# A change to a kernel

A Trainium2 kernel in raw Bass. Each change is traced through the code before it is run; then its result is given, and at the end why.

## The inputs

The reference program's inputs, by name, type and shape:

~~~text
L0_attn_hidden: float32 [8, 512, 128]
L0_attn_Wq: float32 [128, 128]
L0_attn_Wk: float32 [128, 128]
L0_attn_Wv: float32 [128, 128]
L0_attn_conv_q: float32 [128, 4]
L0_attn_conv_k: float32 [128, 4]
L0_attn_conv_v: float32 [128, 4]
L0_attn_Wb: float32 [16, 128]
L0_attn_Wa: float32 [16, 128]
L0_attn_A_log: float32 [16]
L0_attn_dt_bias: float32 [16]
L0_attn_Wg: float32 [128, 128]
L0_attn_norm_w: float32 [8]
L0_attn_Wo: float32 [128, 128]
L0_ffn_w_router: float32 [128, 8]
L0_ffn_w_up: float32 [7, 128, 512]
L0_ffn_w_gate: float32 [7, 128, 512]
L0_ffn_w_down: float32 [7, 512, 128]
L0_ffn_ws_up: float32 [128, 512]
L0_ffn_ws_gate: float32 [128, 512]
L0_ffn_ws_down: float32 [512, 128]
L1_attn_Wq: float32 [128, 128]
L1_attn_bq: float32 [128]
L1_attn_Wk: float32 [128, 128]
L1_attn_bk: float32 [128]
L1_attn_Wv: float32 [128, 128]
L1_attn_bv: float32 [128]
L1_attn_Wo: float32 [128, 128]
L1_attn_bo: float32 [128]
L1_attn_nrope_freq: float32 [1]
L1_ffn_W_r: float32 [128, 128]
L1_ffn_W_k: float32 [128, 128]
L1_ffn_W_v: float32 [128, 128]
L1_ffn_mu_r: float32 [128]
L1_ffn_mu_k: float32 [128]
~~~

## The kernel

This version passes the check below. Parts that the changes do not touch are left out, as marked.

~~~python
from contextlib import ExitStack
import numpy as np
import concourse.bass as bass
from concourse import mybir
F32 = mybir.dt.float32
I32 = mybir.dt.int32
ALU = mybir.AluOpType
ACT = mybir.ActivationFunctionType
AX_X = mybir.AxisListType.X
P = 128
BANK = 512
class Core:
    def __init__(self, nc, ctx):
        self.nc, self.ctx, self.sems = nc, ctx, []
    def sb(self, name, shape, dt=F32, ctx=None):
        return (ctx or self.ctx).enter_context(self.nc.sbuf_tensor(name, shape, dt))
    def sem(self, name):
        self.sems.append(self.nc.alloc_semaphore(name))
        return self.sems[-1]
    def end_layer_part(self):
        self.nc.clear_and_free_semaphores(self.sems)
        self.nc.all_engine_barrier()
        self.sems = []
def bc(ap, axis, n):
    shape = list(ap.shape)
    shape.insert(axis, n)
    return ap.unsqueeze(axis).to_broadcast(shape)
def delta_in(core, g, din):
    nc, B, T = core.nc, g.B, g.T
    TB = T // P
# ... lines 31 to 37 stand in the diff
        sb = lambda n, s, dt=F32: core.sb(n, s, dt, ctx)
        w_rows = sb("A_w_rows", [P, 5, P])
        wba_rows = sb("A_wba_rows", [P, P])
        conv = sb("A_conv", [P, 3, KC])
        taps = sb("A_taps", [P, KC, P])
        wT = sb("A_wT", [P, 4 + KC, P])
        wbaT = sb("A_wbaT", [P, P])
        stats = sb("A_stats", [P, g.NT, 6])
        mv = sb("A_mv", [P, g.NT, 2])
        rstd = sb("A_rstd", [P, g.NT])
# ... lines 48 to 70 stand in the diff
                def load_x(b):
                    sp.dma_start(x[:, b * TB:(b + 1) * TB, :],
                                 x_rows_dram[:, b * TB:(b + 1) * TB, :]).then_inc(s_x[b], 16)
                load_x(0)
                for i, n in enumerate(("Wq", "Wk", "Wv", "Wg", "Wo")):
                    sp.dma_start(w_rows[:, i, :], din["L0_attn_" + n]).then_inc(s_w, 16)
                sp.wait_ge(s_zero, 1)
                sp.dma_start(wba_rows[0:g.NH, :], din["L0_attn_Wb"]).then_inc(s_w, 16)
                sp.dma_start(wba_rows[g.NH:NB2, :], din["L0_attn_Wa"]).then_inc(s_w, 16)
                for i, n in enumerate("qkv"):
                    sp.dma_start(conv[:, i, :], din["L0_attn_conv_" + n]).then_inc(s_w, 16)
                for b in range(1, B):
                    load_x(b)
                for dst, n, times in ((g.norm_w, "norm_w", g.NH), (g.A_log, "A_log", B), (g.dt_bias, "dt_bias", B)):
                    sp.dma_start(dst[:, :], bc(din["L0_attn_" + n], 0, times)).then_inc(s_small, 16)
                for b in range(B):
                    rows = slice(b * g.NH, (b + 1) * g.NH)
# ... lines 88 to 100 stand in the diff
            def _(pool):
                nc.gpsimd.memset(wba_rows[:, :], 0.0).then_inc(s_zero, 1)
                nc.gpsimd.memset(g.ident[:, :], 0.0).then_inc(s_pad, 1)
                pool.wait_ge(s_pad, 1)
                nc.gpsimd.affine_select(out=g.ident[:, :], in_=g.ident[:, :], compare_op=ALU.not_equal,
                                        fill=1.0, base=0, pattern=[[-1, P]],
                                        channel_multiplier=1).then_inc(s_id, 1)
                nc.gpsimd.memset(xnT[:, :, 0:KC - 1], 0.0).then_inc(s_pad, 1)
                for t in range(0, g.NT, 2):
                    if t % (g.NT // 2) == 0:
                        pool.wait_ge(s_rstd, t // (g.NT // 2) + 1)
                    nc.gpsimd.tensor_scalar(xn[:, t, :], x[:, t, :], mv[:, t, 0:1], rstd[:, t:t + 1],
                                            ALU.subtract, ALU.mult).then_inc(s_xnp, 1)
            @block.vector
            def _(dve):
                v = nc.vector
                def statistics(h):
                    for t in range(h * g.NT // 2, (h + 1) * g.NT // 2):
                        if t % TB == 0:
                            dve.wait_ge(s_x[t // TB], 16)
                        v.bn_stats(stats[:, t, :], x[:, t, :]).then_inc(s_st, 1)
                        if t % TB > 0:
                            dve.wait_ge(s_st, t)
                            v.bn_aggr(mv[:, t - 1, :], stats[:, t - 1, :]).then_inc(s_mv, 1)
                        if t % TB == TB - 1:
                            dve.wait_ge(s_st, t + 1)
                            v.bn_aggr(mv[:, t, :], stats[:, t, :]).then_inc(s_mv, 1)
                def normalize(h):
                    sl = slice(h * g.NT // 2, (h + 1) * g.NT // 2)
                    dve.wait_ge(s_std, h + 1)
                    v.reciprocal(rstd[:, sl], rstd[:, sl]).then_inc(s_rstd, 1)
                    dve.wait_ge(s_rstd, h + 1)
                    for t in range(sl.start + 1, sl.stop, 2):
                        v.tensor_scalar(xn[:, t, :], x[:, t, :], mv[:, t, 0:1], rstd[:, t:t + 1],
                                        ALU.subtract, ALU.mult).then_inc(s_xnv, 1)
                statistics(0)
                dve.wait_ge(s_w, 16 * 10)
                for j in range(KC):
                    v.tensor_scalar(taps[:, j, :], w_rows[:, 2, :], conv[:, 2, j:j + 1], None, ALU.mult).then_inc(s_tap, 1)
                normalize(0)
                statistics(1)
                dve.wait_ge(s_wtr, 1)
                v.tensor_copy(wT[:, 0:4, :], bank(2)).then_inc(s_wev, 1)
                dve.wait_ge(s_wtr, 2)
                v.tensor_copy(wT[:, 4:, :], bank(3)).then_inc(s_wev, 1)
                dve.wait_ge(s_wtr, 3)
                v.tensor_copy(g.woT[:, :], bank(4)[:, 0:P]).then_inc(s_wev, 1)
                v.tensor_copy(wbaT[:, :], bank(4)[:, P:2 * P]).then_inc(s_wev, 1)
                normalize(1)
                for b in range(B):
                    outputs = range(2 if folded(b) else 3)
                    for step in range(1, KC):
                        j = KC - 1 - step
                        for i in outputs:
                            c = convs_before(b) + i
                            if step == 1:
# ... lines 157 to 165 stand in the diff
                def std(h):
                    sl = slice(h * g.NT // 2, (h + 1) * g.NT // 2)
# ... lines 168 to 216 stand in the diff
                pe.wait_ge(s_id, 1)
                pe.wait_ge(s_w, 16 * 10)
                for i in range(4):
                    tr = nc.tensor.transpose(bank(2)[:, i * P:(i + 1) * P], w_rows[:, i, :], g.ident[:, :])
                tr.then_inc(s_wtr, 1)
                pe.wait_ge(s_tap, KC)
                for j in range(KC):
                    tr = nc.tensor.transpose(bank(3)[:, j * P:(j + 1) * P], taps[:, j, :], g.ident[:, :])
# ... lines 225 to 260 stand in the diff
    def __call__(self, ins):
        ins.then_inc(self.sem, 1)
        self.n += 1
        self.eng.wait_ge(self.sem, self.n)
def delta_rule(core, g):
    nc, T, D = core.nc, g.T, g.D
    bank = g.bank
    C = 4
    N = T // C
    NB = 16
    M = N // NB
    TC = NB * C
    RP = NB // 2
    SR = 3 * NB
    NP = C * C
    W_OF = [C - d for d in range(C)]
    PREP = 6 + 2 * C
    STEPS = PREP + 2 * C
    PLACE_AT = [PREP // 2 + 2 + i for i in range(C)]
    qk_at = [NB * sum(W_OF[:d]) for d in range(C)]
    kk_at = [None] + [NB * (sum(W_OF) + sum(W_OF[1:d])) for d in range(1, C)]
    with ExitStack() as ctx:
        sb = lambda n, s, dt=F32: core.sb(n, s, dt, ctx)
        kd = sb("B_kd", [P, 2, D, NB, C])
        W = sb("B_W", [P, 2, NB, C, D])
        U = sb("B_U", [P, 2, NB, C, D])
        V = sb("B_V", [P, 2, NB, C, D])
        S = sb("B_S", [P, SR, D, D])
        QK = sb("B_QK", [P, M, NB * NP])
        T2 = sb("B_T2", [P, NB, C - 2])
        T3 = sb("B_T3", [P, 3, NB])
        TW, TU = sb("B_TW", [P, NB, C, C]), sb("B_TU", [P, NB, C, C])
        P1 = sb("B_P1", [P, 2 * RP, C, D, D + 1])
        P2 = sb("B_P2", [P, 2, D * D, C + 1])
        PQ = sb("B_PQ", [P, D, NB * NP])
        XP = sb("B_XP", [P, C * (C + 1) // 2, 2 * D, NB])
        OT = sb("B_OT", [P, 2, D + C, C, NB, D])
        Gam = sb("B_Gam", [P, N])
        kdc, qgc, nbg = sb("B_kdc", [P, N, C]), sb("B_qgc", [P, N, C]), sb("B_nbg", [P, N, C])
        rq, rk = sb("B_rq", [P, T]), sb("B_rk", [P, T])
        ms = rq
        early = OT[:, :, :, :, :, :].rearrange("p a x i n v -> p (a x i n v)")
        E = early[:, 0:C * T].rearrange("p (e t) -> p e t", e=C)
        G = early[:, C * T:2 * C * T].rearrange("p (e t) -> p e t", e=C)
        a_ex, a_s, a_s2, a_p = (early[:, (2 * C + i) * T:(2 * C + i + 1) * T] for i in range(4))
        sqq = early[:, 0:D * T].rearrange("p (d t) -> p d t", d=D)
        sqk = P1[:, :, :, :, :].rearrange("p n i v x -> p (n i v x)")[:, 0:D * T].rearrange("p (d t) -> p d t", d=D)
        zabs = a_p
        cfs = early[:, (2 * C + 4) * T - T:(2 * C + 4) * T]
        (s_dve, s_sq, s_ss, s_z, s_ee, s_ea, s_G, s_E, s_rt, s_sig, s_cf) = (core.sem("B_" + n) for n in (
            "dve", "squares", "norms", "z", "exp_z", "exp_A", "G", "E", "roots", "beta", "coefficients"))
        (s_p1, s_r1, s_p2, s_r2, s_dec, s_ur) = (core.sem("B_" + n) for n in (
            "P1", "R1", "P2", "R2", "decayed", "u_in_ring"))
        (s_pq, s_pqs, s_qk, s_kd, s_prep, s_xp, s_xs, s_w, s_u) = (core.sem("B_" + n) for n in (
            "pq", "pq_summed", "qk", "kd", "prep", "x_products", "x_summed", "w_placed", "u_placed"))
        (s_qg, s_op, s_os, s_oe, s_osq, s_ms, s_rms, s_o, s_pool) = (core.sem("B_" + n) for n in (
            "qg", "o_products", "o_summed", "o_placed", "o_squared", "ms", "rms", "o", "pool"))
        blocks = lambda ap: ap.rearrange("p d (n c) -> p d n c", c=C)
        q4, k4, v4, E4, G4 = (blocks(a) for a in (g.q[:, :, :], g.k, g.v[:, :, :], E, G))
        b3, rq3, rk3 = (a[:, :].rearrange("p (n c) -> p n c", c=C) for a in (g.beta, rq, rk))
        osq = g.q[:, :, :]
        def pairs(ap, at, w):
            return ap[:, at:at + NB * w].rearrange("p (n i) -> p n i", i=w)
        def chunk_pairs(ap, at, w):
            return ap[:, :, at:at + NB * w].rearrange("p m (n i) -> p m n i", i=w)
        with nc.Block() as block:
            @block.tensor
            def _(pe):
                for i in range(2):
                    for d in range(D):
                        if d == 0:
                            pe.wait_ge(s_sq, 2 * i + 1)
                        if d == D // 2:
                            pe.wait_ge(s_sq, 2 * i + 2)
                        mm = nc.tensor.matmul(bank(6 + i), g.ident[:, :], (sqq, sqk)[i][:, d, :],
                                              start=(d == 0), stop=(d == D - 1))
                    mm.then_inc(s_ss, 1)
                def sum_pairs(m):
                    pe.wait_ge(s_pq, m + 1)
                    if m >= 2:
                        pe.wait_ge(s_qk, m - 1)
                    for d in range(D):
                        mm = nc.tensor.matmul(bank(m % 2)[:, 0:NB * NP], g.ident[:, :], PQ[:, d, :],
                                              start=(d == 0), stop=(d == D - 1))
                    mm.then_inc(s_pqs, 1)
                def sum_x(m, i):
# ... lines 347 to 351 left out
                    for j in range(i + 1):
                        mm = nc.tensor.matmul(bank(2 + n % 2)[:, 0:2 * D * NB], g.ident[:, :],
                                              XP[:, i * (i + 1) // 2 + j, :, :].rearrange("p x n -> p (x n)"),
                                              start=(j == 0), stop=(j == i))
                    mm.then_inc(s_xs, 1)
                def sum_o(m):
# ... lines 358 to 360 left out
                    for x in range(D + C):
                        i0 = max(x - D, 0)
                        mm = nc.tensor.matmul(bank(4 + m % 2)[:, i0 * NB * D:], g.ident[:, :],
                                              OT[:, m % 2, x, i0:, :, :].rearrange("p i n v -> p (i n v)"),
                                              start=(x == 0), stop=(x == D + C - 1))
                    mm.then_inc(s_os, 1)
# ... lines 367 to 434 left out
            def _(act):
# ... lines 436 to 451 left out
                def place_x(m, i):
# ... lines 453 to 458 left out
                    nc.scalar.copy(W[:, m % 2, :, i, :], src[:, :, 0:D]).then_inc(s_w, 1)
                    nc.scalar.copy(U[:, m % 2, :, i, :], src[:, :, D:]).then_inc(s_u, 1)
                def u_to_ring(h):
# ... lines 462 to 466 left out
                    nc.scalar.copy(P1[:, n0:n0 + RP, :, :, D].rearrange("p n i v -> p (n i v)"),
                                   U[:, m % 2, n0:n0 + RP, :, :].rearrange("p n i v -> p (n i v)")).then_inc(s_ur, 1)
                def decay(n):
                    act.wait_ge(s_r2, n + 1)
                    nc.scalar.activation(P2[:, n % 2, :, C], S[:, n % SR, :, :].rearrange("p k v -> p (k v)"),
                                         ACT.Copy, scale=Gam[:, n:n + 1]).then_inc(s_dec, 1)
                def place_o(m):
# ... lines 474 to 476 left out
                    for i in range(C):
                        nc.scalar.copy(blocks(g.o[:, :, :])[:, :, m * NB:(m + 1) * NB, i],
# ... lines 479 to 502 left out
            def _(dve):
# ... lines 504 to 556 left out
                v.nop().then_inc(s_cf, 1)
                def wait_prep(m, step):
                    dve.wait_ge(s_prep, m * PREP + min(step, PREP))
                def prep(m, step):
# ... lines 561 to 563 left out
                    if step > 0:
                        wait_prep(m, step)
                    if step == 0:
# ... lines 567 to 571 left out
                    elif step == 1:
                        ins = v.tensor_tensor(T2[:, :, :], T2[:, :, :], kk[2], ALU.add)
                    elif step == 2:
                        ins = v.tensor_tensor(T3[:, 0, :], kk[2][:, :, 1], kk[1][:, :, 0], ALU.mult)
                    elif step == 3:
                        ins = v.tensor_tensor(T3[:, 1, :], kk[1][:, :, 2], T2[:, :, 0], ALU.mult)
                    elif step == 4:
                        ins = v.tensor_tensor(T3[:, 0, :], T3[:, 0, :], T3[:, 1, :], ALU.add)
                    elif step == 5:
                        ins = v.tensor_tensor(T3[:, 2, :], T3[:, 0, :], kk[3][:, :, 0], ALU.add)
                    elif step < PREP:
                        dst, src = ((TW, nbg), (TU, b3))[(step - 6) % 2]
                        d = (step - 6) // 2
                        if d == 0:
                            ins = v.tensor_copy(diag(dst[:, :, :, :], 0), src[:, at, :])
                        else:
                            t = (kk[1], T2[:, :, :], T3[:, 2:3, :].rearrange("p o n -> p n o"))[d - 1]
                            ins = v.tensor_tensor(diag(dst[:, :, :, :], d), t, src[:, at, 0:C - d], ALU.mult)
                    else:
                        i, u = divmod(step - PREP, 2)
# ... lines 592 to 605 left out
                for step in range(STEPS):
                    prep(0, step)
                v.memset(S[:, 0, :, :], 0.0).then_inc(s_r2, 1)
                for n in range(N):
                    m, b = divmod(n, NB)
# ... lines 611 to 645 left out
def delta_out(core, g):
    nc = core.nc
    T, B = g.T, g.B
    with ExitStack() as ctx:
        oT = core.sb("C_oT", [P, B, T], F32, ctx)
        zero = core.sb("C_zero", [P, P], F32, ctx)
        s_x, s_zero, s_filled = core.sem("C_x_loaded"), core.sem("C_zero"), core.sem("C_filled")
        s_oT = [core.sem(f"C_oT{b}") for b in range(B)]
        s_g, s_mm, s_add = (core.sem("C_" + n) for n in ("gated", "mm", "added"))
        with nc.Block() as block:
# ... lines 656 to 669 left out
            def _(dve):
                for b in range(B):
                    dve.wait_ge(s_oT[b], 16)
                    nc.vector.scalar_tensor_tensor(out=oT[:, b, :], in0=oT[:, b, :], scalar=g.norm_w[:, :],
                                                   in1=g.gateT[:, b, :], op0=ALU.mult, op1=ALU.mult).then_inc(s_g, 1)
                dve.wait_ge(s_x, 16)
                for b in range(B):
                    dve.wait_ge(s_mm, b + 1)
# ... lines 678 to 680 left out
            def _(pe):
                for b in range(B):
                    pe.wait_ge(s_g, b + 1)
                    for t in range(4):
                        mm = nc.tensor.matmul(g.bank(b)[:, t * P:(t + 1) * P], oT[:, b, t * P:(t + 1) * P],
                                              g.woT[:, :], start=True, stop=True)
                    mm.then_inc(s_mm, 1)
def layer_norm(core, g, name, xn, xT, pad):
    nc, TB = core.nc, g.T // P
    with ExitStack() as ctx:
# ... lines 691 to 693 left out
        s_st, s_mv, s_std, s_rstd, s_xn, s_tr, s_ev, s_pad = (
            core.sem(f"{name}_{n}") for n in ("stats", "mv", "std", "rstd", "xn", "tr", "evac", "pad"))
        with nc.Block() as block:
            @block.gpsimd
            def _(pool):
                if pad:
                    nc.gpsimd.memset(xT[:, :, 0:pad], 0.0).then_inc(s_pad, 1)
            @block.vector
            def _(dve):
# ... lines 703 to 710 left out
                for t in range(g.NT):
                    nc.vector.tensor_scalar(xn[:, t, :], g.x[:, t, :], mv[:, t, 0:1], rstd[:, t:t + 1],
                                            ALU.subtract, ALU.mult).then_inc(s_xn, 1)
            @block.scalar
            def _(act):
                act.wait_ge(s_mv, g.NT)
                nc.scalar.activation(rstd[:, :], mv[:, :, 1], ACT.Sqrt, bias=g.eps5[:, :]).then_inc(s_std, 1)
                for b in range(g.B):
                    act.wait_ge(s_tr, b + 1)
                    nc.scalar.copy(xT[:, b, pad:], g.bank(b)).then_inc(s_ev, 1)
            @block.tensor
            def _(pe):
                for b in range(g.B):
                    for t in range(TB):
                        pe.wait_ge(s_xn, b * TB + t + 1)
                        tr = nc.tensor.transpose(g.bank(b)[:, t * P:(t + 1) * P], xn[:, b * TB + t, :],
                                                 g.ident[:, :])
                    tr.then_inc(s_tr, 1)
def moe(core, g, din):
    nc, T, B, NT = core.nc, g.T, g.B, g.NT
    E = din["L0_ffn_w_router"].shape[1]
# ... lines 732 to 736 left out
    with ExitStack() as ctx:
        sb = lambda n, s, dt=F32: core.sb(n, s, dt, ctx)
        xn, xT = sb("M_xn", [P, NT, P]), sb("M_xT", [P, B, T])
        layer_norm(core, g, "M_ln", xn, xT, 0)
# ... lines 741 to 745 left out
        slot = sb("M_slot", [P, NT], I32)
        tile_expert = sb("M_tile_expert", [1, NS], I32)
        s_wr, s_ws, s_wx = (core.sem("M_" + n) for n in ("router_loaded", "shared_loaded", "experts_loaded"))
        with ExitStack() as rctx:
            rb = lambda n, s, dt=F32: core.sb(n, s, dt, rctx)
            route(core, g, din, rb, xT, w_r, weight, slot, tile_expert, E, NS, ALPHA, s_wr)
        experts(core, g, din, sb, xn, xT, w_up, w_gate, w_down, ws_up, ws_gate, ws_down,
                slot, tile_expert, weight, NX, HID, HC, NS, s_ws, s_wx)
def route(core, g, din, rb, xT, w_r, weight, slot, tile_expert, E, NS, ALPHA, s_wr):
    nc, NT, T = core.nc, g.NT, g.T
# ... lines 756 to 766 left out
    s_c, s_lg, s_ex, s_sub, s_oh, s_cnt, s_dve = (
        core.sem("R_" + n) for n in ("const", "logits", "exp", "sub", "onehot", "count", "dve"))
    with nc.Block() as block:
# ... lines 770 to 784 left out
        def _(pe):
            pe.wait_ge(s_wr, 16)
            for t in range(NT):
                b, o = t // 4, t % 4 * P
                mm = nc.tensor.matmul(g.bank(0)[:, t * E:(t + 1) * E], xT[:, b, o:o + P], w_r[:, :],
                                      start=True, stop=True)
            mm.then_inc(s_lg, 1)
# ... lines 792 to 801 left out
        def _(dve):
# ... lines 803 to 823 left out
            while w < NT:
                dst = cum[i % 2]
                do(v.tensor_copy(dst[:, 0:w, :], src[:, 0:w, :]))
                do(v.tensor_tensor(dst[:, w:, :], src[:, w:, :], src[:, 0:NT - w, :], ALU.add))
                src, i, w = dst, i + 1, 2 * w
# ... lines 829 to 832 left out
            while w < E:
                dst = end[i % 2]
                do(v.tensor_copy(dst[:, 0:w], esrc[:, 0:w]))
                do(v.tensor_tensor(dst[:, w:], esrc[:, w:], esrc[:, 0:E - w], ALU.add))
                esrc, i, w = dst, i + 1, 2 * w
# ... lines 838 to 848 left out
            do(v.tensor_copy(slot[:, :], slot_f[:, :]))
def experts(core, g, din, sb, xn, xT, w_up, w_gate, w_down, ws_up, ws_gate, ws_down,
            slot, tile_expert, weight, NX, HID, HC, NS, s_ws, s_wx):
    nc, T, B, NT = core.nc, g.T, g.B, g.NT
    bank = g.bank
# ... lines 854 to 860 left out
    s_sc, s_ld = core.sem("X_scattered"), core.sem("X_sorted_loaded")
    s_up, s_gt, s_silu, s_h, s_y, s_yadd = (core.sem("X_s_" + n) for n in ("up", "gate", "silu", "h", "y", "yadd"))
    s_xt, s_xe, s_eu, s_eg, s_es, s_eh, s_et, s_ee, s_ey, s_ye, s_yo, s_gi = (
        core.sem("X_e_" + n) for n in ("xT", "xT_evac", "up", "gate", "silu", "h", "hT", "hT_evac", "y",
                                       "y_evac", "y_written", "gathered"))
    xs_dram = g.sorted_x
    s_fin = core.sem("X_added")
    with nc.Block() as block:
# ... lines 869 to 886 left out
        def _(pool):
            for t in range(NT):
                nc.gpsimd.indirect_dma_start(xs_dram, bass.IndirectOffsetOnAxis(slot[:, t:t + 1], 0),
                                             xn[:, t, :], None).then_inc(s_sc, 16)
            pool.wait_ge(s_sc, 16 * NT)
            pool.wait_ge(s_yo, 16 * NS)
            for t in range(NT):
                nc.gpsimd.indirect_dma_start(xn[:, t, :], None, g.sorted_y[0:NS * P, :],
                                             bass.IndirectOffsetOnAxis(slot[:, t:t + 1], 0)).then_inc(s_gi, 16)
            pool.wait_ge(s_gi, 16 * NT)
        @block.tensor
        def _(pe):
            pe.wait_ge(s_ws, 48)
            def shared_down(b):
# ... lines 901 to 903 left out
                for t in range(T // P):
                    for c in range(HC):
                        mm = nc.tensor.matmul(bank(4 + b % 2)[:, t * P:(t + 1) * P],
                                              hT[:, b % 2, c, t * P:(t + 1) * P], ws_down[:, c, :],
                                              start=(c == 0), stop=(c == HC - 1))
                mm.then_inc(s_y, 1)
# ... lines 910 to 925 left out
            def x_columns(q):
                if q >= 1:
                    pe.wait_ge(s_xe, q)
                for t in range(4):
                    tr = nc.tensor.transpose(bank(4)[:, t * P:(t + 1) * P], xd[:, q * 4 + t, :], g.ident[:, :])
                tr.then_inc(s_xt, 1)
            def h_columns(j):
# ... lines 933 to 935 left out
                for c in range(HC):
                    tr = nc.tensor.transpose(bank(5 + j % 2)[:, c * P:(c + 1) * P], h[:, j % 2, c * P:(c + 1) * P],
                                             g.ident[:, :])
                tr.then_inc(s_et, 1)
            def down(j, e):
# ... lines 941 to 943 left out
                for c in range(HC):
                    mm = nc.tensor.matmul(bank(7)[:, 0:P], eT[:, j % 2, c * P:(c + 1) * P],
                                          w_down[:, bass.ds(e * (HC * P) + c * P, P)],
                                          start=(c == 0), stop=(c == HC - 1))
                mm.then_inc(s_ey, 1)
            x_columns(0)
            experts_of = {}
            for j in range(NS):
                if j % 4 == 0 and j // 4 + 1 < NG:
                    if j >= 4:
                        pe.wait_ge(s_ey, j - 2)
                    x_columns(j // 4 + 1)
# ... lines 956 to 972 left out
        def _(act):
            for n in range(B * HC):
# ... lines 975 to 977 left out
                nc.scalar.activation(sg[:, n % 2, :], bank(2 + n % 2), ACT.Silu).then_inc(s_silu, 1)
            act.wait_ge(s_h, B * HC)
            def x_evac(q):
# ... lines 981 to 983 left out
                nc.scalar.copy(xdT[:, q % 2, :], bank(4)).then_inc(s_xe, 1)
            def y_evac(j):
                act.wait_ge(s_ey, j + 1)
                act.wait_ge(s_xt, j // 4 + 1)
                nc.scalar.copy(xd[:, j, :], bank(7)[:, 0:P]).then_inc(s_ye, 1)
            x_evac(0)
            for j in range(NS):
# ... lines 991 to 995 left out
                nc.scalar.activation(sg[:, j % 2, :], bank(2 + j % 2), ACT.Silu).then_inc(s_es, 1)
                if j >= 1:
# ... lines 998 to 1000 left out
                    nc.scalar.copy(eT[:, (j - 1) % 2, :], bank(5 + (j - 1) % 2)).then_inc(s_ee, 1)
# ... lines 1002 to 1005 left out
            nc.scalar.copy(eT[:, (NS - 1) % 2, :], bank(5 + (NS - 1) % 2)).then_inc(s_ee, 1)
# ... lines 1007 to 1013 left out
        def _(dve):
# ... lines 1015 to 1034 left out
            for t in range(NT):
                v.scalar_tensor_tensor(out=g.x[:, t, :], in0=xn[:, t, :], scalar=weight[:, t:t + 1],
                                       in1=g.x[:, t, :], op0=ALU.mult, op1=ALU.add).then_inc(s_fin, 1)
def attention(core, g, din):
    nc, T, B, NT = core.nc, g.T, g.B, g.NT
    bank = g.bank
# ... lines 1041 to 1047 left out
    with ExitStack() as ctx:
        sb = lambda n, s, dt=F32: core.sb(n, s, dt, ctx)
# ... lines 1050 to 1055 left out
        with ExitStack() as pctx:
# ... lines 1057 to 1068 left out
            s_w, s_b, s_rot, s_dve, s_act = (core.sem("T_" + n) for n in ("w", "b", "rot", "dve", "act"))
            s_io, s_mm, s_t, s_q, s_vm, s_ve = (core.sem("T_" + n) for n in ("iota", "mm", "t", "q", "vmm", "vevac"))
            s_f1, s_f2, s_f3, s_z, s_tab, s_bo = (core.sem("T_" + n) for n in ("f1", "f2", "f3", "zero", "tab", "bo"))
            with nc.Block() as block:
                @block.sync
                def _(sp):
                    for i, n in enumerate(("Wq", "Wk", "Wv")):
# ... lines 1076 to 1080 left out
                    for i, n in enumerate(("bq", "bk")):
# ... lines 1082 to 1118 left out
                def _(act):
# ... lines 1120 to 1125 left out
                    nc.scalar.activation(freq[:, 3:4], ch[:, 0:1], ACT.Exp, scale=freq[:, 2:3]).then_inc(s_act, 1)
                    act.wait_ge(s_tab, 1)
                    nc.scalar.activation(sin[:, 1, :], ang[:, :], ACT.Sin).then_inc(s_act, 1)
                    nc.scalar.activation(sq[:, :], ang[:, :], ACT.Sin, scale=0.5).then_inc(s_act, 1)
                @block.vector
                def _(dve):
# ... lines 1132 to 1139 left out
                    v.nop().then_inc(s_rot, 1)
# ... lines 1141 to 1156 left out
                    v.nop().then_inc(s_f3, 1)
                    dve.wait_ge(s_act, 1)
# ... lines 1159 to 1162 left out
                    dve.wait_ge(s_act, 3)
# ... lines 1164 to 1171 left out
                    for b in range(B):
                        for i in range(2):
                            n = b * 2 + i
                            dve.wait_ge(s_mm, 2 * n + 1)
# ... lines 1176 to 1179 left out
                            dve.wait_ge(s_mm, 2 * n + 2)
# ... lines 1181 to 1187 left out
                def _(pe):
                    pe.wait_ge(s_rot, 1)
                    for b in range(B):
                        for i in range(2):
                            for k in range(2):
# ... lines 1193 to 1195 left out
                                nc.tensor.matmul(bank(2 * i + k), w[:, i + 3 * k, :], xT[:, b, :],
                                                 start=True, stop=True).then_inc(s_mm, 1)
                        if b >= 2:
                            pe.wait_ge(s_ve, b - 1)
                        for t in range(KT):
                            mm = nc.tensor.matmul(bank(4 + b % 2)[:, t * P:(t + 1) * P],
                                                  xT[:, b, t * P:(t + 1) * P], w[:, 2, :], start=True, stop=True)
                        mm.then_inc(s_vm, 1)
        with ExitStack() as actx:
            ab = lambda n, s, dt=F32: core.sb(n, s, dt, actx)
            pr = ab("U_p", [P, 3, T])
            pT = ab("U_pT", [P, 2, T])
            nmax, ssum = ab("U_nmax", [P, B * NHD * KT]), ab("U_sum", [P, B * NHD * KT])
            oT = ab("U_oT", [P, 2, T])
            s_sc, s_mx, s_ex, s_pt, s_pe, s_pv, s_rc, s_or, s_ot, s_oe, s_y, s_ya = (
                core.sem("U_" + n) for n in ("scores", "max", "exp", "pT", "pT_evac", "pv", "recip", "o", "oT",
                                             "oT_evac", "y", "added"))
            N = B * NHD * KT
            def where(n):
                b, rest = divmod(n, NHD * KT)
                qt, h = divmod(rest, NHD)
                return b, h, qt
            with nc.Block() as block:
                @block.tensor
                def _(pe):
# ... lines 1221 to 1226 left out
                    def turn(n):
# ... lines 1228 to 1230 left out
                        for c in range(KT):
                            tr = nc.tensor.transpose(bank(3 + n % 2)[:, c * P:(c + 1) * P],
                                                     pr[:, n % 3, c * P:(c + 1) * P], g.ident[:, :])
                        tr.then_inc(s_pt, 1)
                    def values(n):
# ... lines 1236 to 1239 left out
                        for c in range(KT):
                            mm = nc.tensor.matmul(bank(5 + n % 2)[:, 0:P], pT[:, n % 2, c * P:(c + 1) * P],
                                                  vr[:, b * KT + c, :], start=(c == 0), stop=(c == KT - 1))
                        mm.then_inc(s_pv, 1)
# ... lines 1244 to 1260 left out
                def o_evac(act, t):
                    act.wait_ge(s_ot, t + 1)
                    nc.scalar.copy(oT[:, t % 2, 0:P], bank(7)[:, 0:P]).then_inc(s_oe, 1)
# ... lines 1264 to 1305 left out
def channel_mix(core, g, din, out):
    nc, T, B, NT = core.nc, g.T, g.B, g.NT
    bank = g.bank
    KT = T // P
    with ExitStack() as ctx:
        sb = lambda n, s, dt=F32: core.sb(n, s, dt, ctx)
        xn = sb("D_xn", [P, NT, P])
        xT = sb("D_xT", [P, B, 1 + T])
        layer_norm(core, g, "D_ln", xn, xT, 1)
        w, wT = sb("D_w", [P, 3, P]), sb("D_wT", [P, 3, P])
# ... lines 1316 to 1319 left out
        s_w, s_mu, s_wt, s_we, s_im = (core.sem("D_" + n) for n in ("w", "mu", "wT", "wT_evac", "imu"))
        s_pv, s_mx, s_k, s_r, s_rel, s_ka, s_sig, s_v, s_rv, s_o = (
            core.sem("D_" + n) for n in ("prev", "mixed", "k", "r", "relu", "kact", "sig", "v", "rv", "o"))
        s_out = g.s_out
        out_v = out.rearrange("b (t p) c -> b p t c", p=P)
        with nc.Block() as block:
            @block.sync
            def _(sp):
                for i, n in enumerate(("W_r", "W_k", "W_v")):
# ... lines 1329 to 1336 left out
            def _(pe):
                pe.wait_ge(s_w, 48)
                for i in range(3):
                    tr = nc.tensor.transpose(bank(0)[:, i * P:(i + 1) * P], w[:, i, :], g.ident[:, :])
                tr.then_inc(s_wt, 1)
                pe.wait_ge(s_we, 1)
                def values(b):
# ... lines 1344 to 1346 left out
                    for t in range(KT):
                        mm = nc.tensor.matmul(bank(4 + b % 2)[:, t * P:(t + 1) * P], ka[:, b % 2, t * P:(t + 1) * P],
                                              wT[:, 2, :], start=True, stop=True)
                    mm.then_inc(s_v, 1)
                for b in range(B):
# ... lines 1352 to 1355 left out
                    nc.tensor.matmul(bank(b % 2), wT[:, 1, :], mix[:, b % 2, 1, :], start=True, stop=True).then_inc(s_k, 1)
                    for t in range(KT):
                        mm = nc.tensor.matmul(bank(2 + b % 2)[:, t * P:(t + 1) * P],
                                              mix[:, b % 2, 0, t * P:(t + 1) * P], wT[:, 0, :], start=True, stop=True)
                    mm.then_inc(s_r, 1)
# ... lines 1361 to 1363 left out
            def evac(act, b):
# ... lines 1365 to 1373 left out
            def _(act):
                act.wait_ge(s_im, 1)
                for b in range(B):
# ... lines 1377 to 1379 left out
                    for i in range(2):
                        nc.scalar.activation(mix[:, b % 2, i, :], xT[:, b, 0:T], ACT.Copy,
                                             scale=imu[:, i:i + 1]).then_inc(s_pv, 1)
                    if b >= 1:
                        evac(act, b - 1)
                evac(act, B - 1)
# ... lines 1386 to 1391 left out
            def _(dve):
# ... lines 1393 to 1396 left out
                v.tensor_copy(wT[:, :, :].rearrange("p a c -> p (a c)"), bank(0)[:, 0:3 * P]).then_inc(s_we, 1)
                def gate(b):
                    dve.wait_ge(s_v, b + 1)
                    dve.wait_ge(s_sig, b + 1)
                    if b >= 2:
                        dve.wait_ge(s_o, b - 1)
                    v.tensor_tensor(rv[:, b % 2, :], r[:, b % 2, :], bank(4 + b % 2), ALU.mult).then_inc(s_rv, 1)
                for b in range(B):
# ... lines 1405 to 1410 left out
                    if b >= 2:
                        gate(b - 2)
                act_k(dve, B - 1)
                gate(B - 2)
                gate(B - 1)
# ... lines 1416 to 1424 left out
def build(nc, din, out):
    ctx = ExitStack()
    with ctx:
        core = Core(nc, ctx)
        g = Globals()
        g.B, g.T, H = din["L0_attn_hidden"].shape
# ... lines 1431 to 1433 left out
        g.KC = din["L0_attn_conv_q"].shape[1]
# ... lines 1435 to 1437 left out
        g.bank = lambda i: psum[i][:, :]
# ... lines 1439 to 1442 left out
        s_eps = core.sem("eps")
# ... lines 1444 to 1453 left out
        with ExitStack() as actx:
            sb = lambda n, s: core.sb(n, s, F32, actx)
            g.woT, g.norm_w = sb("woT", [P, P]), sb("norm_w", [P, 1])
            g.gateT = sb("gateT", [P, g.B, g.T])
# ... lines 1458 to 1494 left out
~~~

## The check

Each version is built for the chip and then run in the instruction-level simulator with its race detector on. The run must end, and the outputs must be finite and agree with the reference within bounds. A version can fail by a data race, a semaphore race, a deadlock, NaN or inf, wrong values, a read of memory that it has not written, or a refusal by the build. The simulator fills memory that was never written with NaN and refuses most reads of bytes that still belong to an earlier tile.

## Change 1, to the kernel above

~~~diff
--- before.py
+++ after.py
@@ -31,7 +31,9 @@
     KC = g.KC
     NB2 = 2 * g.NH
     bank = g.bank
-    NOUT, RING = 5, 6
+    ring = lambda n: bank(2 + n % 6)
+    pair = lambda n: bank(n % 2)
+    SLOTS = 9
     folded = lambda b: b % 2 == 1
     convs_before = lambda b: 3 * b - b // 2
     with ExitStack() as ctx:
@@ -48,23 +50,21 @@
         x = sb("A_x", [P, g.NT, P])
         xn = sb("A_xn", [P, g.NT, P])
         xnT = sb("A_xnT", [P, B, KC - 1 + T])
-        proj = sb("A_proj", [P, 6, T])
+        proj = sb("A_proj", [P, SLOTS, T])
         ab = sb("A_ab", [NB2, 2, T])
         s_x = [core.sem(f"A_x_loaded{b}") for b in range(B)]
         s_w, s_small, s_id, s_zero = (core.sem("A_" + n) for n in ("w_loaded", "small_loaded", "identity", "zeros"))
         s_st, s_mv, s_std, s_rstd = (core.sem("A_" + n) for n in ("stats", "mv", "std", "rstd"))
-        s_xnp, s_xnv, s_tr, s_ev, s_pad = (core.sem("A_" + n) for n in ("xn_pool", "xn_dve", "tr", "evac", "pad"))
+        s_xnp, s_xnv, s_pad = (core.sem("A_" + n) for n in ("xn_pool", "xn_dve", "pad"))
         s_tap, s_wtr, s_wev = (core.sem("A_" + n) for n in ("tap", "wtr", "wevac"))
-        s_mm, s_first, s_step, s_conv, s_fv, s_gate, s_act, s_abc = (core.sem("A_" + n) for n in (
-            "mm", "first_tap", "conv_step", "convolved", "folded_v", "gate", "act", "abcopy"))
-        s_outs = [core.sem(f"A_moved{i}") for i in range(6)]
+        s_mm, s_pair, s_read, s_first, s_step, s_conv, s_fv, s_act = (core.sem("A_" + n) for n in (
+            "mm", "pair", "pair_read", "first_tap", "conv_step", "convolved", "folded_v", "act"))
+        s_outs = [core.sem(f"A_moved{i}") for i in range(SLOTS)]
         s_abm = [core.sem(f"A_abmoved{i}") for i in range(2)]
         x_rows_dram = g.x_dram.rearrange("b t c -> (b t) c").rearrange("(n p) c -> p n c", p=P)
         def taken(n):
-            b, i = divmod(n, NOUT)
-            if i < 2 or (i == 2 and not folded(b)):
-                return s_conv, convs_before(b) + i + 1
-            return ((s_fv, (b + 1) // 2), (s_gate, b + 1), (s_abc, b + 1))[i - 2]
+            b, i = divmod(n, 3)
+            return (s_fv, (b + 1) // 2) if i == 2 and folded(b) else (s_conv, convs_before(b) + i + 1)
         with nc.Block() as block:
             @block.sync
             def _(sp):
@@ -88,13 +88,13 @@
                     for i, dst in enumerate((g.q, g.k, g.v)):
                         n = b * 3 + i
                         sp.wait_ge(s_act, n + 1)
-                        sp.dma_start(dst[rows, :, :], proj[:, n % 6, :]).then_inc(s_outs[n % 6], 16)
-                    sp.wait_ge(s_abc, b + 1)
+                        sp.dma_start(dst[rows, :, :], proj[:, n % SLOTS, :]).then_inc(s_outs[n % SLOTS], 16)
+                    sp.wait_ge(s_read, 3 * b + 4)
                     sp.dma_start(g.beta[rows, :], ab[0:g.NH, b % 2, :]).then_inc(s_abm[b % 2], 16)
                     sp.dma_start(g.z[rows, :], ab[g.NH:, b % 2, :]).then_inc(s_abm[b % 2], 16)
                 sp.wait_ge(s_small, 16 * 3)
-                for s in s_outs:
-                    sp.wait_ge(s, 16 * (3 * B // 6))
+                for i, s in enumerate(s_outs):
+                    sp.wait_ge(s, 16 * ((3 * B - i + SLOTS - 1) // SLOTS))
                 for s in s_abm:
                     sp.wait_ge(s, 16 * B)
             @block.gpsimd
@@ -157,9 +157,9 @@
                                 dve.wait_ge(s_first, c + 1)
                             else:
                                 dve.wait_ge(s_step, (KC - 2) * convs_before(b) + (step - 2) * len(outputs) + i + 1)
-                            acc = proj[:, (b * 3 + i) % 6, step:]
+                            acc = proj[:, (b * 3 + i) % SLOTS, step:]
                             v.scalar_tensor_tensor(
-                                out=acc, in0=bank(2 + (b * NOUT + i) % RING)[:, 0:T - step], scalar=conv[:, i, j:j + 1],
+                                out=acc, in0=ring(b * 3 + i)[:, 0:T - step], scalar=conv[:, i, j:j + 1],
                                 in1=acc, op0=ALU.mult, op1=ALU.add).then_inc(s_conv if step == KC - 1 else s_step, 1)
             @block.scalar
             def _(act):
@@ -168,49 +168,53 @@
                     act.wait_ge(s_mv, sl.stop)
                     nc.scalar.activation(rstd[:, sl], mv[:, sl, 1], ACT.Sqrt, bias=g.eps5[:, :]).then_inc(s_std, 1)
                 def x_columns(b):
-                    act.wait_ge(s_tr, b + 1)
-                    nc.scalar.copy(xnT[:, b, KC - 1:], bank(b % 2)).then_inc(s_ev, 1)
+                    r = max(3 * b - 2, 0)
+                    act.wait_ge(s_pair, r + 1)
+                    nc.scalar.copy(xnT[:, b, KC - 1:], pair(r)).then_inc(s_read, 1)
+                def gate(b):
+                    act.wait_ge(s_pair, 3 * b + 3)
+                    nc.scalar.activation(g.gateT[:, b, :], pair(3 * b + 2), ACT.Silu).then_inc(s_read, 1)
+                def beta_and_decay(b):
+                    act.wait_ge(s_pair, 3 * b + 4)
+                    if b >= 2:
+                        act.wait_ge(s_abm[b % 2], 32 * (b // 2))
+                    nc.scalar.copy(ab[:, b % 2, :], pair(3 * b + 3)[0:NB2, :]).then_inc(s_read, 1)
                 def first_taps(b):
                     for i in range(2 if folded(b) else 3):
-                        m, n = b * 3 + i, b * NOUT + i
+                        n = b * 3 + i
                         act.wait_ge(s_mm, n + 1)
-                        if m >= 6:
-                            act.wait_ge(s_outs[m % 6], 16 * (m // 6))
-                        nc.scalar.activation(proj[:, m % 6, :], bank(2 + n % RING), ACT.Copy,
+                        if n >= SLOTS:
+                            act.wait_ge(s_outs[n % SLOTS], 16 * (n // SLOTS))
+                        nc.scalar.activation(proj[:, n % SLOTS, :], ring(n), ACT.Copy,
                                              scale=conv[:, i, KC - 1:KC]).then_inc(s_first, 1)
                 def activate(b):
                     for i in range(3):
-                        m, n = b * 3 + i, b * NOUT + i
-                        slot = proj[:, m % 6, :]
+                        n = b * 3 + i
+                        slot = proj[:, n % SLOTS, :]
                         if i == 2 and folded(b):
                             act.wait_ge(s_mm, n + 1)
-                            if m >= 6:
-                                act.wait_ge(s_outs[m % 6], 16 * (m // 6))
-                            nc.scalar.activation(slot, bank(2 + n % RING), ACT.Silu).then_inc(s_fv, 1)
+                            if n >= SLOTS:
+                                act.wait_ge(s_outs[n % SLOTS], 16 * (n // SLOTS))
+                            nc.scalar.activation(slot, ring(n), ACT.Silu).then_inc(s_fv, 1)
                             act.wait_ge(s_fv, (b + 1) // 2)
                             nc.scalar.nop().then_inc(s_act, 1)
                         else:
                             act.wait_ge(s_conv, convs_before(b) + i + 1)
                             nc.scalar.activation(slot, slot, ACT.Silu).then_inc(s_act, 1)
-                def gate_and_decay(b):
-                    n = b * NOUT + 3
-                    act.wait_ge(s_mm, n + 1)
-                    nc.scalar.activation(g.gateT[:, b, :], bank(2 + n % RING), ACT.Silu).then_inc(s_gate, 1)
-                    act.wait_ge(s_mm, n + 2)
-                    if b >= 2:
-                        act.wait_ge(s_abm[b % 2], 32 * (b // 2))
-                    nc.scalar.copy(ab[:, b % 2, :], bank(2 + (n + 1) % RING)[0:NB2, :]).then_inc(s_abc, 1)
                 std(0)
                 x_columns(0)
                 std(1)
-                x_columns(1)
                 for b in range(B):
                     first_taps(b)
+                    if b + 1 < B:
+                        x_columns(b + 1)
+                    else:
+                        act.wait_ge(s_pair, 3 * b + 2)
+                        nc.scalar.nop().then_inc(s_read, 1)
+                    gate(b)
                     if b >= 1:
                         activate(b - 1)
-                    gate_and_decay(b)
-                    if b + 2 < B:
-                        x_columns(b + 2)
+                    beta_and_decay(b)
                 activate(B - 1)
             @block.tensor
             def _(pe):
@@ -225,36 +229,42 @@
                 tr.then_inc(s_wtr, 1)
                 nc.tensor.transpose(bank(4)[:, 0:P], w_rows[:, 4, :], g.ident[:, :])
                 nc.tensor.transpose(bank(4)[:, P:2 * P], wba_rows[:, :], g.ident[:, :]).then_inc(s_wtr, 1)
+                def free(r):
+                    if r >= 2:
+                        pe.wait_ge(s_read, r - 1)
                 def x_columns(b):
-                    if b >= 2:
-                        pe.wait_ge(s_ev, b - 1)
+                    r = max(3 * b - 2, 0)
+                    free(r)
                     pe.wait_ge(s_xnp, (b + 1) * TB // 2)
                     pe.wait_ge(s_xnv, (b + 1) * TB // 2)
                     for t in range(TB):
-                        tr = nc.tensor.transpose(bank(b % 2)[:, t * P:(t + 1) * P], xn[:, b * TB + t, :],
+                        tr = nc.tensor.transpose(pair(r)[:, t * P:(t + 1) * P], xn[:, b * TB + t, :],
                                                  g.ident[:, :])
-                    tr.then_inc(s_tr, 1)
+                    tr.then_inc(s_pair, 1)
                 x_columns(0)
-                x_columns(1)
                 pe.wait_ge(s_wev, 4)
                 pe.wait_ge(s_pad, 2)
                 for b in range(B):
-                    pe.wait_ge(s_ev, b + 1)
-                    for i in range(NOUT):
-                        n = b * NOUT + i
-                        if n >= RING:
-                            pe.wait_ge(*taken(n - RING))
-                        o = bank(2 + n % RING)
+                    pe.wait_ge(s_read, max(3 * b - 1, 1))
+                    for i in range(3):
+                        n = b * 3 + i
+                        if n >= 6:
+                            pe.wait_ge(*taken(n - 6))
                         if i == 2 and folded(b):
                             for j in range(KC):
-                                mm = nc.tensor.matmul(o, wT[:, 4 + j, :], xnT[:, b, j:j + T],
+                                mm = nc.tensor.matmul(ring(n), wT[:, 4 + j, :], xnT[:, b, j:j + T],
                                                       start=(j == 0), stop=(j == KC - 1))
                         else:
-                            mm = nc.tensor.matmul(o, wT[:, i, :] if i < 4 else wbaT[:, :], xnT[:, b, KC - 1:],
-                                                  start=True, stop=True)
+                            mm = nc.tensor.matmul(ring(n), wT[:, i, :], xnT[:, b, KC - 1:], start=True, stop=True)
                         mm.then_inc(s_mm, 1)
-                    if b + 2 < B:
-                        x_columns(b + 2)
+                    if b + 1 < B:
+                        x_columns(b + 1)
+                    else:
+                        nc.tensor.nop().then_inc(s_pair, 1)
+                    for i, w in enumerate((wT[:, 3, :], wbaT[:, :])):
+                        r = 3 * b + 2 + i
+                        free(r)
+                        nc.tensor.matmul(pair(r), w, xnT[:, b, KC - 1:], start=True, stop=True).then_inc(s_pair, 1)
 class Chain:
     def __init__(self, eng, sem):
         self.eng, self.sem, self.n = eng, sem, 0
~~~

### Trace

1. The diff, hunk by hunk.
   - Setup: `NOUT, RING` go; `ring(n)` = banks 2..7, `pair(n)` = banks 0 and 1, `SLOTS = 9`.
   - Buffers and semaphores: `proj` grows from 6 to 9 slots. `s_tr`, `s_ev`, `s_gate`, `s_abc` go; `s_pair`, `s_read` come; `s_outs` has 9 members; `taken` counts three outputs per b.
   - SP: slots by `n % SLOTS`, `s_read >= 3*b + 4` before the `ab` DMAs, new final counts.
   - DVE: `acc` slot and source bank.
   - ACT: `x_columns`, `gate`, `beta_and_decay`, slot waits, loop order, a `nop` on the last b.
   - PE: `free(r)`, `x_columns` through `pair`, ring waits, a `nop` on the last b, gate and beta matmuls through `pair`.

2. Sizes. `early` in `delta_rule` spans (2C+4)·T = 6144 elements of `OT`, which holds 2·(D+4)·4·16·D. D = 4 gives 4096, too few; D = 8 gives 12288. With B·NH filling 128 partitions and NH·D = 128, B = 8 and NH = 16 fit. T = 512, and `bank(b)` in `delta_out` accepts b up to 7. Trips below use B = 8.

3. Space. `proj` grows by 3·2048 = 6144 bytes. The A part is near 83 KB: x, xn, xnT about 16 KB each, `proj` 18 KB, weights and taps under 11 KB, `ab` 4 KB. The B part alone has `OT` 49152, `P1` 18432, `S` 12288, `XP` 10240, `QK` and `PQ` 8192 each, `kd`, W, U, V 4096 each, and more. That exceeds 120 KB in its own scope, so A does not set the peak. Semaphores rise from 40 to 41 in this part, against the 256 on the core, of which some are reserved.

4. Pair numbering. PE issues `x_columns(0)` as r=0. Then b gives r=3b+1 (columns of b+1), 3b+2 (gate), 3b+3 (beta). For b=0: 1, 2, 3; b=1: 4, 5, 6; b=7: 22 (nop), 23, 24. `max(3 * b - 2, 0)` gives 1 for b=1 and 19 for b=7, which agree. ACT reads in the order columns(b+1), gate(b), beta(b), the same r order. `activate(b - 1)` between them leaves `s_read` alone.

5. Pair reuse. r=2 writes bank 0 after `s_read >= 1` (r=0 read); r=3 writes bank 1 after `s_read >= 2`; r=12 waits for 11, so r=10 is read. While only real reads increment `s_read`, every overwrite follows its bank's last read. `pe.wait_ge(s_read, max(3 * b - 1, 1))` gives 1, 2, 5, ..., 20; r=19 is read at count 20, so xnT of b=7 is written before its matmuls.

6. Ring reuse. n=6 waits `taken(0)` = `s_conv` 1; n=8 waits `s_conv` 3; n=9 waits for `convs_before(1)+1` = 4; n=11 waits `s_fv` 1; n=23 waits `taken(17)` = `s_fv` 3. The last DVE step follows the earlier steps through `s_step`, and these follow the ACT first tap through `s_first`. `s_conv` therefore covers all reads. Weight transposes in banks 2, 3 and 4 are released by `s_wev` 4.

7. Output slots. n=9 waits `s_outs[0] >= 16`, n=18 waits 32, so slot reuse follows each store. At the end slot 0 expects (24+8)//9 = 3 (n=0, 9, 18), slot 5 expects 27//9 = 3 (5, 14, 23), slot 6 expects 26//9 = 2 (6, 15). All match.

8. Can the order deadlock? b=0: PE does n=0..2, then r=1; ACT reads it, allowing r=3. b=1: n=3..5 need no ring wait. b=3: n=11 needs `s_fv` 1, from `activate(1)` in ACT trip 2 after gate(2); PE supplied r=8 in trip 2. ACT trip 3 needs `s_outs[0..2]`, from `activate(0)` in trip 1. The last trip has the same shape, with both nops supplying count 23. No cycle appears.

9. `ab` reuse. SP waits `s_read >= 3b+4`, meaning r=3b+3 copied: 4 for b=0, 22 for b=6, 25 for b=7. ACT waits `32 * (b // 2)`, the full count of both stores. The counts are right if each increment arrives in r order.

10. Do increments on `s_pair` arrive in r order at the last b? After r=21 (beta of b=6, count 22), PE issues n=21, 22 and 23, then `nc.tensor.nop().then_inc(s_pair, 1)`. The Trainium skill's PSUM page says a nop is sequencer-only: it waits for earlier instructions to be dispatched, not completed, and its increment is no completion signal. So something must order it behind the r=21 matmul. PE waits in between are `s_read >= 20` (r=19), `s_conv` 14 and 15, and `s_fv` 3.

11. Can any of those imply r=21 complete? `s_fv` 3 is `activate(5)`, run in ACT trip 6 after `gate(6)` and before `beta_and_decay(6)`. It proves r=20 done, not r=21. ACT then sits at `act.wait_ge(s_pair, 3 * b + 4)` = 22 for b=6. That wait can be met by 21 matmul/transpose increments plus the nop, instead of r=21's increment. Two different increments can meet one wait. In usual timing r=21 is long finished, with three groups behind it, but no wait establishes that.

12. The ACT nop has the same form. After `nc.scalar.copy(ab[:, b % 2, :], ...)` for b=6 (r=21, `s_read` 22), ACT issues first taps n=21 and 22, waits `s_mm`, `s_outs` and `s_pair >= 23`, then `nc.scalar.nop().then_inc(s_read, 1)`. None of those waits is on `s_read` 22 or on the taps' own `s_first`. The PE nop provides 23 without involving the copy. So PE's `free(23)` can count this nop in place of the copy. That would let gate of b=7 write bank 1 during the copy's read.

13. Does the existing nop in `activate` have the same gap? It follows `act.wait_ge(s_fv, (b + 1) // 2)`, and that activation is later on the FIFO ACT queue than the previous `s_act` producer. Its wait orders both the data and the counts. The two new nops have no such wait. The lines before `v.nop()` on `s_cf`, `s_rot` and `s_f3` are left out and settle nothing.

14. Operands. `pair(...)[0:NB2, :]` reads 32 partitions of PSUM on ACT; the matmul writes all 128 from `wbaT`, whose padding columns come from zeroed `wba_rows`. Gate and beta outputs are 512 fp32, one bank each. These are legal and written before being read.

15. Weighing. Rings, slots, totals, space and progress all hold. What remains is the pair of unguarded nops at b=7: `s_pair >= 22` and `s_read >= 22` can each be met by a nop while the real producer is in flight. Usual timing would give right values, so the failure hinges on ordering being checked, which the race detector does. The forecast is a semaphore race, first on `s_pair` or `s_read` in the last trip. The doubt is whether a nop is modelled as completing behind earlier work on its engine.

Verdict before the run: it fails with a semaphore race (chance of passing: 36 in 100).

### Result

The version failed with a semaphore race.

~~~text
SemaphoreRace: Activation (I-605) waits for semaphore $125 A_pair >= 22, which can be met by PE (I-785) (incremented it to 22) and also by PE (I-796) (incremented it to 23): on hardware the wait may pass after either.
~~~

## Trying a fix

Steps 10 and 11 found it: I-605 is `beta_and_decay(6)` waiting for `A_pair` 22, I-785 the r=21 matmul, I-796 the last-trip PE nop. Step 12's ACT nop has the same slip on `s_read`. Each nop must first wait for its semaphore's 22, `3 * b + 1`.

~~~diff
--- before.py
+++ after.py
@@ -211,4 +211,5 @@
                     else:
                         act.wait_ge(s_pair, 3 * b + 2)
+                        act.wait_ge(s_read, 3 * b + 1)
                         nc.scalar.nop().then_inc(s_read, 1)
                     gate(b)
@@ -261,4 +262,5 @@
                         x_columns(b + 1)
                     else:
+                        pe.wait_ge(s_pair, 3 * b + 1)
                         nc.tensor.nop().then_inc(s_pair, 1)
                     for i, w in enumerate((wT[:, 3, :], wbaT[:, :])):
~~~

Entries r=0 to r=21 supply exactly 22 increments on each semaphore, so each nop now comes after the increments that the earlier waits counted. Both awaited producers stand earlier on their own engines: the r=21 matmul needs only `s_read` 20, and its copy needs only earlier work. The waits therefore add no cycle and no space. The remaining risk is a race that the first message hid, above all between a nop and the next increment; the existing `s_act` nop makes that unlikely. Chance of passing: 89 in 100.

The patched version passed the check.

The run confirms that with the two waits the reported race is gone and that the check finds no other fault; the patched version was not run on a chip. It is a cure: each nop follows the counted completions. No run tested either wait alone; by the code, PE's wait removes the reported race and the ACT wait guards the other nop. No intended overlap is lost, since `free(23)` already asks for the b=6 copy. PE's wait could also stand before n=21, which would hold back those matmuls.

## Why change 1 failed

A nop's increment waits only for the dispatch of earlier work, not for its completion: the rule is on the Trainium skill's PSUM page, and the message, which names the nop as able to meet the wait for 22, agrees with it. By that page a chip is exposed too: `ab` could be copied from bank 1 while the matmul is in flight (not run). The earlier passing kernel had neither of these two nops and no shared pair counter.

The trace in hindsight. The forecast was right, and steps 10 and 11 decided it. Step 8 has one slip: "ACT trip 3 needs `s_outs[0..2]`". b=3 is folded, so `first_taps(3)` handles only n=9 and 10 and needs slots 0 and 1; n=11 waits in `activate(3)`, a trip later. The no-cycle finding stands. Step 2 inferred B = 8 from sizes, and the message's counts agree. The doubt of step 15, whether a nop counts as completing behind earlier work, is settled for this checker. Step 12's second fault, the ACT nop on `s_read`, was not reported; the patched version orders that nop as well.

To carry over. When a nop increments a counter also raised by matmuls or copies on its engine, to fill a skipped turn, check that a wait or an explicit drain before the nop covers the previous increment's completion, or that the nop is ordered after every wait for the lower count; otherwise such a wait may be met by either.
